# A change to a kernel

A Trainium2 kernel in raw Bass. Each change is traced through the code before it is run; then its result is given, and at the end why.

## The inputs

From the reference program:

~~~python
kernel_name = 'mk_adj_ffn_d1_adj_r2_5cd2df'
~~~

The reference program's inputs, by name, type and shape:

~~~text
x: float32 [8, 1024, 128]
adj: int32 [1024, 1024]
L0_gnn_Wq: float32 [128, 128]
L0_gnn_bq: float32 [128]
L0_gnn_Wk: float32 [128, 128]
L0_gnn_bk: float32 [128]
L0_gnn_Wv: float32 [128, 128]
L0_gnn_bv: float32 [128]
L0_gnn_Wo: float32 [128, 128]
L0_gnn_bo: float32 [128]
L0_gnn_gamma: float32 [128]
L0_gnn_beta: float32 [128]
L0_ffn_Wg: float32 [128, 8]
L0_ffn_bg: float32 [8]
L0_ffn_W1: float32 [8, 128, 256]
L0_ffn_b1: float32 [8, 256]
L0_ffn_W2: float32 [8, 256, 128]
L0_ffn_b2: float32 [8, 128]
~~~

## The kernel

This version passes the check below. Parts that the changes do not touch are left out, as marked.

~~~python
import collections
from contextlib import ExitStack
import numpy as np
import concourse.bass as bass
from concourse import mybir
F32 = mybir.dt.float32
BF16 = mybir.dt.bfloat16
I32 = mybir.dt.int32
U32 = mybir.dt.uint32
ALU = mybir.AluOpType
ACT = mybir.ActivationFunctionType
AXIS = mybir.AxisListType
P = 128
BATCH, SEQ, D = 8, 1024, 128
HEADS, DH = 4, 32
EXPERTS, HIDDEN = 8, 256
BLOCK = 512
TILES = BLOCK // P
TOKENS = BATCH * SEQ
BLOCKS = TOKENS // BLOCK
CHUNKS = SEQ // P
STEPS = BLOCKS * CHUNKS
SQUARES = BLOCK // DH
LN_EPS = 1e-5
SCORE_SCALE = 1.0 / float(np.sqrt(DH))
CLIP = 10.0 * float(np.sqrt(DH))
LAG = 2
E_RING = 3
PARTS = 12
PAIRS = [(a, b) for a in range(EXPERTS) for b in range(a + 1, EXPERTS)]
NP = len(PAIRS)
ROOM = TOKENS // P + 1
SPARE = NP * ROOM
ROW = 260
ID_AT = 2 * D
NOWHERE = 1 << 20
FFN_TILES = (TOKENS + NP * (P - 1)) // P
WAY_IN = HIDDEN + 2
WIDE = WAY_IN + HIDDEN
XT_RING, XN_RING, W_RING, H_RING, O_RING = 9, 3, 3, 3, 6
COPIED_ACT = 12
def sure(v):
    return (v + 1) * TILES - NP * (P - 1) // P
GROUPS = [(12, 0, sure(12)), (14, sure(12), sure(14)), (15, sure(14), FFN_TILES)]
REST = len(GROUPS) - 1
GROUP_OF = {at: g for g, (_, at, _) in enumerate(GROUPS)}
MASKED_AT = GROUPS[REST][1]
LONGEST = max(end - at for _, at, end in GROUPS)
SLOTS = FFN_TILES + 2
SPREAD = [0, 1, 4, 9, 15, 22, 32, 34]
SPAN = SPREAD[-1] + 1
LOWEST = -3.0e38
def code_of(a, b):
    return float(SPREAD[a] + SPREAD[b])
def need(eng, sem, value):
    if value > 0:
        eng.wait_ge(sem, value)
LATE = BLOCKS - 2
def is_block(u):
    return 0 <= u < BLOCKS
def done(u):
    return min(max(u + 1, 0), BLOCKS)
def graph_transformer_layer(nc, x, adjT, wqT, bq, wkT, bk, wvT, bv, woT, bo, gamma, beta,
                            wg, bg, w1, b1T, w2, b2, out):
    ctx = ExitStack()
    with ctx:
        def sb(name, shape, dt=F32):
            return ctx.enter_context(nc.sbuf_tensor(name, shape, dt))
        def sem(name):
            return ctx.enter_context(nc.semaphore(name))
        def sems(name, n):
            return [sem(f"{name}_{k}") for k in range(n)]
        def bank(name, shape):
            return ctx.enter_context(nc.psum_tensor(name, shape, F32))
        x_blocks = x.rearrange("b n d -> (b n) d").rearrange("(v t p) d -> v p t d", t=TILES, p=P)
        out_rows = out.rearrange("b n d -> (b n) d")
        sorted_tiles = nc.dram_tensor("sorted_rows", (SPARE + 1, P, ROW), F32).ap()
        sorted_rows = sorted_tiles.rearrange("a p d -> (a p) d")
        ident = sb("ident", [P, P])
        tri = sb("tri", [P, P], BF16)
        all_ones = sb("all_ones", [P, P], BF16)
# ... lines 82 to 91 left out
        W_Q, W_K, W_V, W_O = range(4)
# ... lines 93 to 105 left out
        b2_rep = sb("b2_rep", [P, EXPERTS, D])
        near = sb("near", [P, 6 * SEQ])
        near_u = near[:].bitcast(U32)
        x_in, xn = (near[:, k * SEQ:(k + 1) * SEQ].rearrange("p (a t d) -> p a t d", a=2, t=TILES) for k in (3, 4))
        xnT = near[:, 5 * SEQ:6 * SEQ].rearrange("p (a n) -> p a n", a=2)
        xnT_bo = sb("xnT_bo", [P, 4, BLOCK])
        q_last, k_last = sb("q_last", [P, BLOCK]), sb("k_last", [P, SEQ])
        v_last = sb("v_last", [P, CHUNKS, D])
        qT = [q_last[:], near[:, 0:BLOCK], near[:, BLOCK:2 * BLOCK]]
        kT = [near[:, SEQ:2 * SEQ], k_last[:]]
        v_sb = [near[:, 2 * SEQ:3 * SEQ].rearrange("p (c d) -> p c d", d=D), v_last[:]]
        e = sb("e", [P, E_RING, HEADS, BLOCK])
        ctx_part = sb("ctx_part", [P, PARTS, SQUARES, DH])
# ... lines 119 to 134 left out
        NG = len(GROUPS)
# ... lines 136 to 161 left out
        owner = sb("owner", [NP, NG, LONGEST])
        table = sb("table", [1, FFN_TILES, 4], I32)
        ln = {}
        both = {name: sb(f"ln13_{name}", [P, 2 * TILES, size])
                for name, size in (("mv", 3), ("minus", 1), ("var", 1), ("rstd", 1), ("shift", 1))}
        for n in ("1", "2", "3"):
            if n == "2":
                of = {name: sb(f"ln2_{name}", [P, TILES, size])
                      for name, size in (("mv", 3), ("minus", 1), ("var", 1), ("rstd", 1), ("shift", 1))}
            else:
                at = int(n) // 3 * TILES
                of = {name: both[name][:, at:at + TILES, :] for name in both}
            ln[n] = dict(stats=sb(f"ln{n}_stats", [P, TILES, 6]), **of,
                         s_stats=sem(f"ln{n}_stats_ready"), s_mv=sem(f"ln{n}_mv_ready"),
                         s_minus=sem(f"ln{n}_minus_ready"), s_var=sem(f"ln{n}_var_ready"),
                         s_rstd=sem(f"ln{n}_rstd_ready"), s_shift=sem(f"ln{n}_shift_ready"),
                         s_out=sem(f"ln{n}_out_ready"), name=n)
        scores_ps = bank("scores_ps", [P, HEADS, BLOCK])
        ctx_ps = bank("ctx_ps", [P, BLOCK])
        z_ps = bank("z_ps", [P, BLOCK])
        job_ps = [bank(f"job_ps{k}", [P, BLOCK]) for k in range(2)]
        def turned_x2_ps(v):
            return job_ps[1] if v < LATE - 2 else job_ps[0]
        def rank_ps(v):
            return job_ps[0] if v in (12, 14) else job_ps[1]
        def turned_ps(v):
            return job_ps[1] if v == 1 else job_ps[0]
        def k_ps(v):
            return job_ps[1] if v <= 1 else job_ps[0]
        def v_ps(v):
            return job_ps[1] if v == 1 else job_ps[0]
        def q_ps(v):
            return (ctx_ps, job_ps[1], job_ps[0])[min(v, 2)]
        table_ps = [job_ps[0]] + [job_ps[1]] * (len(GROUPS) - 1)
        twice_ps = table_ps[REST][:, 2 * P:2 * P + GROUPS[REST][2] - GROUPS[REST][1]]
        experts, part_flat = bound_mem[:, 0, :], bound_mem[:, 1, :]
        B2_SPAN = (EXPERTS - 1) * WIDE + D
        b2_pair = sb("b2_pair", [P, B2_SPAN])
        xt_at = [6 * SEQ + (k - XT_RING) * ROW for k in range(XT_RING)]
        e_flat = e[:].rearrange("p a b c -> p (a b c)")
        xT_at = [k * P for k in range(XN_RING)]
        hid_at = [xT_at[-1] + P + k * 4 * P for k in range(H_RING)]
        o_at = [hid_at[-1] + 4 * P + k * D for k in range(O_RING)]
        wc_at = [k * 2 * WAY_IN for k in range(W_RING)]
        x2b_at = [W_RING * 2 * WAY_IN + k * D for k in range(2)]
        x_loaded = sems("x_loaded", 2)
        post_loaded = sems("post_loaded", 2)
# ... lines 209 to 267 left out
        table_filled, table_ready = sem("table_filled"), sem("table_ready")
        xt_loaded = sems("xt_loaded", XT_RING)
        xt_filled = sem("xt_filled")
        xt_turned = sem("xt_turned")
        w_copied, w_copied_act = sem("w_copied"), sem("w_copied_act")
        hidden_pre = sem("hidden_pre")
        hidden_ready = sem("hidden_ready")
        y_ready = sem("y_ready")
        x2b_ready = sem("x2b_ready")
        o_ready = sem("o_ready")
        out_stored = sems("out_stored", XT_RING)
        both_minus, both_rstd = sem("both_minus_ready"), sem("both_rstd_ready")
        HALF0_D = CHUNKS // 2
        block = ctx.enter_context(nc.Block())
        @block.sync
        def _(sp):
            def row(ap, n, parts=P):
                return ap.rearrange("(a n) -> a n", a=1).to_broadcast([parts, n])
            def column(ap):
                return ap.rearrange("(p a) -> p a", a=1)
            def load_x(v):
                need(sp, ln["1"]["s_out"], v - 1)
                sp.dma_start(x_in[:, v % 2], x_blocks[v]).then_inc(x_loaded[v % 2], 16)
# ... lines 291 to 311 left out
            def load_post(v):
                need(sp, x2_ready, v - 1)
                sp.dma_start(x_post[:, v % 2], x_blocks[v]).then_inc(post_loaded[v % 2], 16)
# ... lines 315 to 332 left out
            sp.wait_ge(q_filled, BLOCKS)
            for i in range(FFN_TILES):
                if i in GROUP_OF:
                    g = GROUP_OF[i]
                    sp.wait_ge(table_ready, g + 1)
                    for k in range(3):
                        sp.wait_ge(scattered[k], 16 * TILES * len(range(k, GROUPS[g][0] + 1, 3)))
                if i == XT_RING:
                    load_post(BLOCKS - 1)
                at = sp.value_load(table[0:1, i, 0:1], min_val=0, max_val=SPARE * P)
                r = i % XT_RING
                need(sp, out_stored[r], 16 * (i // XT_RING))
                sp.dma_start(near[:, xt_at[r]:xt_at[r] + ROW], sorted_rows[bass.ds(at, P), :])\
                    .then_inc(xt_loaded[r], 16)
            for r in range(XT_RING):
                sp.wait_ge(out_stored[r], 16 * len(range(r, FFN_TILES, XT_RING)))
        @block.tensor
        def _(pe):
            def scores(s):
# ... lines 352 to 357 left out
                for h in range(HEADS):
                    rows_of = slice(DH * h, DH * (h + 1))
                    ins = pe.matmul(scores_ps[:, h, :], kT[u // 2 % 2][rows_of, j * P:(j + 1) * P],
                                    qT[u % 3][rows_of, :], start=True, stop=True)
                ins.then_inc(score_ready, 1)
            def context(s):
# ... lines 364 to 368 left out
                for h in range(HEADS):
                    rows_of = slice(DH * h, DH * (h + 1))
                    ins = pe.matmul(ctx_ps[rows_of, :], v_sb[u // 2 % 2][:, j, rows_of], e[:, s % E_RING, h, :],
                                    start=True, stop=True)
                ins.then_inc(ctx_ready, 1)
                if j == 0:
                    need(pe, z_turned, u)
                for h in range(HEADS):
                    rows_of = slice(DH * h, DH * (h + 1))
                    ins = pe.matmul(z_ps[rows_of, :], one_column[:, j, :], e[:, s % E_RING, h, :],
                                    start=j == 0, stop=j == CHUNKS - 1, skip_group_check=True)
                ins.then_inc(z_added, 1)
            def turn_xn(v):
                pe.wait_ge(ln["1"]["s_out"], v + 1)
                need(pe, one_hot_ready, done(v - 5))
                if v == 1:
                    pe.wait_ge(k_ready, 1)
                if v == 2:
                    pe.wait_ge(v_ready, 1)
                for t in range(TILES):
                    ins = pe.transpose(turned_ps(v)[:, t * P:(t + 1) * P], xn[:, v % 2, t, :], ident[:])
                ins.then_inc(xnT_filled, 1)
            def keys(v):
                if v == 0:
                    pe.wait_ge(xnT_ready, 1)
                    pe.wait_ge(bias_ready, 1)
                else:
                    pe.wait_ge(xnT_bo_ready, v + 1)
                pe.matmul(k_ps(v)[:], w_proj[:, W_K, :], xnT[:, v % 2, :], start=True, stop=True)\
                    .then_inc(k_filled, 1)
            def values(v):
                pe.wait_ge(k_ready, v + 1)
                if v == 0:
                    pe.wait_ge(xnT_bo_ready, 1)
                for t in range(TILES):
                    cols = slice(t * P, (t + 1) * P)
                    ins = pe.matmul(v_ps(v)[:, cols], xnT[:, v % 2, cols], w_proj[:, W_V, :], start=True, stop=True)
                ins.then_inc(v_filled, 1)
            def queries(v):
                need(pe, v_ready, v + 1 if v else 0)
                pe.matmul(q_ps(v)[:], w_proj[:, W_Q, :], xnT[:, v % 2, :], start=True, stop=True)\
                    .then_inc(q_filled, 1)
            def turn_xn2(v):
# ... lines 412 to 418 left out
                for t in range(TILES):
                    ins = pe.transpose(turned_x2_ps(v)[:, t * P:(t + 1) * P], x_rows[:, v % 3, t, 0:D], ident[:])
                ins.then_inc(xn2T_filled, 1)
            def gate(v):
                pe.wait_ge(xn2T_ready, v + 1)
                need(pe, q_ready, done(v + 4))
                if v == 0:
                    pe.wait_ge(gates_spread, 1)
                for t in range(TILES):
                    ins = pe.matmul(job_ps[0][:, t * SPAN:(t + 1) * SPAN], xn2T[:, t * P:(t + 1) * P], wg_sb[:],
                                    start=True, stop=True)
                ins.then_inc(gate_filled, 1)
            def rank(v):
                pe.wait_ge(one_hot_ready, v + 1)
                if v == 15:
                    pe.wait_ge(table_ready, 2)
                if rank_ps(v) is job_ps[1]:
                    need(pe, ln["2"]["s_out"], done(v if v == 13 else v + 1))
                to = rank_ps(v)[:, 0:(TILES + 1) * NP].rearrange("p (t n) -> p t n", n=NP)
                pe.matmul(to[:, 0:TILES, :], tri[:], one_hot[:], start=True, stop=False, skip_group_check=True)
                pe.matmul(to[:, TILES, :], all_ones[:], one_hot[:, TILES - 1, :], start=False, stop=False,
                          skip_group_check=True)
                for t in range(TILES - 1):
                    pe.matmul(to[:, t + 1:TILES + 1, :], all_ones[:],
                              one_hot[:, t:t + 1, :].to_broadcast([P, TILES - t, NP]),
                              start=False, stop=False, skip_group_check=True)
                if v == 0:
                    pe.wait_ge(ranks_begun, 1)
                before = first_rank[0:1] if v == 0 else totals[:, (v - 1) % 2]
                pe.matmul(to[:], one_row[:], before.to_broadcast([1, TILES + 1, NP]), start=False, stop=True,
                          skip_group_check=True).then_inc(rank_filled, 1)
            def project(v, tiles=range(TILES)):
                pe.wait_ge(ctxT_ready, v + 1)
                need(pe, ranks_ready, done(v - 1 if v == 14 else v - 2))
                if v <= LATE - 2:
                    need(pe, xn2T_ready, v)
                if v == 15:
                    pe.wait_ge(ln["2"]["s_out"], 15)
                pe.wait_ge(xnT_bo_ready, v + 1)
                for t in tiles:
                    cols = slice(t * P, (t + 1) * P)
                    pe.transpose(job_ps[1][:, cols], xnT_bo[:, v % 4, cols], ident[:])
                    ins = pe.matmul(job_ps[1][:, cols], ctxT[:, cols], w_proj[:, W_O, :], start=False, stop=True,
                                    skip_group_check=True)
                if TILES - 1 in tiles:
                    ins.then_inc(proj_filled, 1)
# ... lines 465 to 476 left out
                ins.then_inc(n_col_filled, 1)
            def ends(g):
                pe.wait_ge(t_col_ready, g + 1)
                pe.matmul(table_ps[g][0:NP, 8:9], tri_pairs[:], t_col[:, g:g + 1], start=True, stop=True)\
                    .then_inc(end_filled, 1)
            def lookup(g):
                n = GROUPS[g][2] - GROUPS[g][1]
                pe.wait_ge(owner_ready, g + 1)
                pe.wait_ge(row_of_ready, g + 1)
                to = table_ps[g][0:1, 16:16 + 4 * n].rearrange("a (k i) -> a k i", k=4)
                if g == REST:
                    pe.wait_ge(twice_own_ready, 1)
                    pe.matmul(twice_ps, all_ones[0:NP, :], twice_own[:, 0:n], start=True, stop=True)
                pe.matmul(to[:, 0, :], one_column[0:NP, 0, 0:1], row_of[:, g, 0:n], start=True, stop=True)
                for k in range(3):
                    ins = pe.matmul(to[:, 1 + k, :], offsets[:, k:k + 1], owner[:, g, 0:n], start=True, stop=True)
                ins.then_inc(table_filled, 1)
            def turn_tile(i):
                r = i % XT_RING
                pe.wait_ge(xt_loaded[r], 16 * (i // XT_RING + 1))
                need(pe, xt_turned, i - 1)
                if i == 0:
                    pe.wait_ge(clipped, STEPS)
                pe.transpose(scores_ps[:, 2 + i % 2, 0:P], near[:, xt_at[r]:xt_at[r] + D], ident[:])\
                    .then_inc(xt_filled, 1)
            def first_product(i):
                pe.wait_ge(xt_turned, i + 1)
                need(pe, hidden_ready, 4 * (i - 1))
                xT = e_flat[:, xT_at[i % XN_RING]:xT_at[i % XN_RING] + P]
                for k in range(4):
                    if k % 2 == 0:
                        if i < COPIED_ACT:
                            pe.wait_ge(w_copied_act, 2 * i + 1 + k // 2)
                        else:
                            pe.wait_ge(w_copied, 2 * (i - COPIED_ACT) + 1 + k // 2)
                    at = wc_at[i % W_RING] + k // 2 * WAY_IN + k % 2 * P
                    ins = pe.matmul(scores_ps[:, i % 2, k * P:(k + 1) * P], part_flat[:, at:at + P], xT,
                                    start=True, stop=True)
                ins.then_inc(hidden_pre, 1)
            ways_out = {}
            def load_ways_out(i):
                if i in GROUP_OF:
                    pe.wait_ge(table_ready, GROUP_OF[i] + 1)
                if i == 0:
                    pe.wait_ge(experts_loaded, 16 * 4)
                _, ways_out[i] = nc.values_load_multi_w_load_instructions(
                    table[0:1, i, 1:3], engines=(mybir.EngineType.PE,), min_val=0, max_val=(EXPERTS - 1) * WIDE,
                    skip_runtime_bounds_check_because="a tile has one pair or none, and these are its constants")
            def second_product(i):
                to = (ctx_ps, z_ps)[i % 2][:, 0:D]
                need(pe, o_ready, i - 1)
                if i == 0:
                    pe.wait_ge(ctx_turned, STEPS)
                if i == 1:
                    pe.wait_ge(z_turned, BLOCKS)
                for k in range(4):
                    pe.wait_ge(hidden_ready, 4 * i + k + 1)
                    h_at = hid_at[i % H_RING] + k * P
                    w_out = experts[:, WAY_IN + k % 2 * D:WAY_IN + k % 2 * D + (EXPERTS - 1) * WIDE + D]
                    ins = pe.matmul(to, e_flat[:, h_at:h_at + P], w_out[:, bass.ds(ways_out[i][k // 2], D)],
                                    start=k == 0, stop=k == 3)
                ins.then_inc(y_ready, 1)
            pe.wait_ge(ident_ready, 1)
            pe.wait_ge(proj_loaded, 16 * 8)
            pe.matmul(job_ps[1][:, 0:1], w_proj[:, W_O, :], bv_sb[:], start=True, stop=True).then_inc(bias_filled, 1)
            turn_xn(0)
            keys(0)
            queries(0)
            for u in range(BLOCKS):
                for j in range(CHUNKS):
                    s = u * CHUNKS + j
# ... lines 548 to 597 left out
            for k in range(SLOTS):
                if k < FFN_TILES:
                    turn_tile(k)
                if k < LAG:
# ... lines 602 to 606 left out
                if k == 12:
                    project(15)
                if k == 13:
                    rank(14)
                if k == 16:
                    columns(1)
                if k == 18:
                    ends(1)
                if k == 20:
                    turn_xn2(15)
                if k == 21:
                    lookup(1)
                if k == 23:
                    rank(15)
                if k == 24:
                    columns(2)
                if k == 26:
                    ends(2)
                if k == 29:
                    lookup(2)
                if k >= 2:
                    load_ways_out(k - 2)
                if 1 <= k <= FFN_TILES:
                    first_product(k - 1)
                if k == 2:
                    rank(13)
                if k == 11:
                    gate(14)
                if k == 21:
                    gate(15)
                if k >= 2:
                    second_product(k - 2)
                if k == 2:
                    project(14)
        @block.scalar
        def _(act):
            def exponentials(s):
                act.wait_ge(clipped, s + 1)
                every = e[:, s % E_RING]
                nc.scalar.activation(every, every, ACT.Exp, scale=SCORE_SCALE).then_inc(exp_done, 1)
            def normalise(l, v, dst, src):
                act.wait_ge(l["s_shift"], v + 1)
                for t in range(TILES):
                    ins = nc.scalar.activation(dst[:, t, :], src[:, t, :], ACT.Identity, bias=l["shift"][:, t, :],
                                               scale=l["rstd"][:, t, :])
                ins.then_inc(l["s_out"], 1)
            def normalise_x(v):
                need(act, xnT_filled, v - 1)
                normalise(ln["1"], v, xn[:, v % 2], x_in[:, v % 2])
            def normalise_proj(v):
                need(act, x2_ready, v)
                normalise(ln["2"], v, n2, job_ps[1][:].rearrange("p (t d) -> p t d", d=D))
            def normalise_x2(v):
                normalise(ln["3"], v, x_rows[:, v % 3, :, 0:D], x_rows[:, v % 3, :, D:2 * D])
            def drain_xnT(v):
                act.wait_ge(xnT_filled, v + 1)
                nc.scalar.activation(xnT[:, v % 2, :], turned_ps(v)[:], ACT.Copy).then_inc(xnT_ready, 1)
                need(act, proj_filled, done(v - 4))
                if v == 0:
                    act.wait_ge(bias_ready, 1)
                nc.scalar.activation(xnT_bo[:, v % 4, :], turned_ps(v)[:], ACT.Identity, bias=bo_all[:, 0:1])\
                    .then_inc(xnT_bo_ready, 1)
            def drain_k(v):
                act.wait_ge(k_filled, v + 1)
                need(act, clipped, CHUNKS * 2 * (v // 2 - 1))
                nc.scalar.activation(kT[v // 2 % 2][:, v % 2 * BLOCK:(v % 2 + 1) * BLOCK], k_ps(v)[:], ACT.Identity,
                                     bias=bk_sb[:, 0:1]).then_inc(k_ready, 1)
            def drain_v(v):
                act.wait_ge(v_filled, v + 1)
                need(act, ctx_ready, CHUNKS * 2 * (v // 2 - 1))
                nc.scalar.activation(v_sb[v // 2 % 2][:, v % 2 * TILES:(v % 2 + 1) * TILES, :],
                                     v_ps(v)[:].rearrange("p (t d) -> p t d", d=D), ACT.Copy).then_inc(v_ready, 1)
            def drain_q(v):
                act.wait_ge(q_filled, v + 1)
                need(act, clipped, CHUNKS * (v - 2))
                nc.scalar.activation(qT[v % 3], q_ps(v)[:], ACT.Identity, bias=bq_sb[:, 0:1])\
                    .then_inc(q_ready, 1)
            def drain_xn2T(v):
                act.wait_ge(xn2T_filled, v + 1)
                need(act, gate_filled, v)
                nc.scalar.activation(xn2T[:], turned_x2_ps(v)[:], ACT.Copy).then_inc(xn2T_ready, 1)
            def drain_turned(i):
                act.wait_ge(xt_filled, i + 1)
                need(act, hidden_pre, i - XN_RING + 1)
                at = xT_at[i % XN_RING]
                nc.scalar.activation(e_flat[:, at:at + P], scores_ps[:, 2 + i % 2, 0:P], ACT.Copy)\
                    .then_inc(xt_turned, 1)
            ways_in = {}
            def load_ways_in(i):
                if i in GROUP_OF:
                    act.wait_ge(table_ready, GROUP_OF[i] + 1)
                _, ways_in[i] = nc.values_load_multi_w_load_instructions(
                    table[0:1, i, 1:3], engines=(mybir.EngineType.Activation,), min_val=0,
                    max_val=(EXPERTS - 1) * WIDE,
                    skip_runtime_bounds_check_because="a tile has one pair or none, and these are its constants")
            def copy_weights(i):
                if i == 0:
                    act.wait_ge(clipped, STEPS)
                    act.wait_ge(experts_loaded, 16 * 4)
                need(act, y_ready, i - W_RING + 1)
                for k in range(2):
                    at = wc_at[i % W_RING] + k * WAY_IN
                    nc.scalar.activation(part_flat[:, at:at + WAY_IN], experts[:, bass.ds(ways_in[i][k], WAY_IN)],
                                         ACT.Copy).then_inc(w_copied_act, 1)
            def gelus(i):
                need(act, y_ready, i - H_RING + 1)
                act.wait_ge(hidden_pre, i + 1)
                for k in range(4):
                    bias_at = wc_at[i % W_RING] + k // 2 * WAY_IN + HIDDEN + k % 2
                    h_at = hid_at[i % H_RING] + k * P
                    nc.scalar.activation(e_flat[:, h_at:h_at + P], scores_ps[:, i % 2, k * P:(k + 1) * P], ACT.Gelu,
                                         bias=part_flat[:, bias_at:bias_at + 1]).then_inc(hidden_ready, 1)
            act.wait_ge(half_ready, 1)
            nc.scalar.activation(minus_one[:], minus_half[:], ACT.Copy, scale=2.0).then_inc(one_ready, 1)
            act.wait_ge(proj_loaded, 16 * 8)
            act.wait_ge(ident_ready, 1)
            normalise_x(0)
            drain_xnT(0)
            drain_k(0)
            drain_q(0)
            normalise_x(1)
            drain_v(0)
            for u in range(BLOCKS):
                for j in range(CHUNKS):
                    s = u * CHUNKS + j
                    exponentials(s)
                    if u == 0:
                        if j == 1:
                            drain_xnT(1)
                            normalise_x(2)
                        if j == 2:
# ... lines 738 to 767 left out
            for k in range(SLOTS):
                if k == 0:
                    act.wait_ge(z_added, STEPS - 1)
                if k == E_RING - 1:
                    act.wait_ge(z_added, STEPS)
                if k < FFN_TILES:
                    drain_turned(k)
                if k < COPIED_ACT:
                    load_ways_in(k)
                    copy_weights(k)
                if k == 5:
                    normalise_proj(14)
                if k == 9:
                    normalise_x2(14)
                if k == 11:
                    drain_xn2T(14)
                if k == 15:
                    normalise_proj(15)
                if k == 19:
                    normalise_x2(15)
                if k == 21:
                    drain_xn2T(15)
                if 1 <= k <= FFN_TILES:
                    gelus(k - 1)
        @block.vector
        def _(dve):
            def begin_statistics(l, v, src):
                need(dve, l["s_out"], v)
                for t in range(TILES):
                    ins = dve.bn_stats(l["stats"][:, t, :], src[:, t, :])
                ins.then_inc(l["s_stats"], 1)
            def end_statistics(l, v):
                dve.wait_ge(l["s_stats"], v + 1)
                for t in range(TILES):
                    ins = dve.bn_aggr(l["mv"][:, t, 0:2], l["stats"][:, t, :])
                ins.then_inc(l["s_mv"], 1)
                dve.wait_ge(l["s_mv"], v + 1)
                if v == 0:
                    dve.wait_ge(ident_ready, 1)
                dve.tensor_reduce(l["var"][:, :, 0], l["mv"][:, :, 1:3], AXIS.X, ALU.add).then_inc(l["s_var"], 1)
            def statistics(l, v, src):
                begin_statistics(l, v, src)
                end_statistics(l, v)
            def prepare_bound(half, c):
                dve.wait_ge(adj_loaded[2 * half + c // 4], 16)
                dve.tensor_scalar(bound[:, half, c, :], bound_i[:, half, c, :], 0.0, 2 * CLIP, ALU.not_equal, ALU.mult)\
                    .then_inc(bound_raw_d, 1)
                dve.wait_ge(bound_raw_d, c + 1)
                dve.tensor_scalar(bound[:, half, c, :], bound[:, half, c, :], CLIP, None, ALU.subtract)\
                    .then_inc(bound_d, 1)
            def clip(s):
# ... lines 819 to 823 left out
                need(dve, z_added, s - E_RING + 1)
                to = bound[:, u % 2, j:j + 1, :].to_broadcast([P, HEADS, BLOCK])
                dve.wait_ge(score_ready, s + 1)
                dve.scalar_tensor_tensor(out=e[:, s % E_RING], in0=scores_ps[:], scalar=-CLIP, in1=to,
                                         op0=ALU.max, op1=ALU.min).then_inc(clipped, 1)
            def turn(s):
                dve.wait_ge(ctx_ready, s + 1)
                u, j = divmod(s - PARTS, CHUNKS)
                if u >= 0:
                    need(dve, ctx_added, (CHUNKS - 1) * u + max(j, 1))
                dve.transpose(ctx_part[:, s % PARTS, :, :].rearrange("p a b -> p (a b)"), ctx_ps[:])\
                    .then_inc(ctx_turned, 1)
            def invert_sums(v):
                dve.wait_ge(z_added, CHUNKS * (v + 1))
                dve.transpose(z_part[:].rearrange("p a b -> p (a b)"), z_ps[:]).then_inc(z_turned, 1)
                dve.wait_ge(z_turned, v + 1)
                need(dve, ctx_scaled, CHUNKS // 2 * (v - 1))
                dve.reciprocal(z_inv[:, v % 2].rearrange("p k s a -> p s (k a)"), z_part[:, :, 0:CHUNKS])\
                    .then_inc(z_inverted, 1)
            def scale_last(j):
                at = (CHUNKS * (BLOCKS - 1) + j) % PARTS
                pair = ctx_part[:, at:at + 2]
                dve.wait_ge(z_inverted, BLOCKS)
                dve.wait_ge(ctx_turned, STEPS)
                dve.tensor_tensor(pair, pair, z_inv[:, (BLOCKS - 1) % 2, j:j + 2].to_broadcast([P, 2, SQUARES, DH]),
                                  ALU.mult).then_inc(last_scaled, 1)
            def add_last(j):
                v = BLOCKS - 1
                to, at = ctx_sum[:, v % 2], (CHUNKS * v + j) % PARTS
                dve.wait_ge(last_scaled, j // 2 + 1)
                if j == 1:
                    need(dve, ctxT_ready, v - 1)
                    first = ctx_part[:, at - 1]
                else:
                    dve.wait_ge(ctx_added, (CHUNKS - 1) * v + j - 1)
                    first = to
                dve.tensor_tensor(to, first, ctx_part[:, at], ALU.add).then_inc(ctx_added, 1)
            def turn_sum(v):
                dve.wait_ge(ctx_added, (CHUNKS - 1) * (v + 1))
                need(dve, proj_filled, v)
                dve.transpose(ctxT[:], ctx_sum[:, v % 2].rearrange("p a b -> p (a b)")).then_inc(ctxT_ready, 1)
# ... lines 865 to 895 left out
            def sum_biases(a):
                if a == 0:
                    dve.wait_ge(rows_loaded, 16 * 5)
                at, n = PAIRS.index((a, a + 1)), EXPERTS - 1 - a
                dve.tensor_tensor(b2_pair[:, at * D:(at + n) * D].rearrange("p (n d) -> p n d", d=D),
                                  b2_rep[:, a + 1:EXPERTS, :], b2_rep[:, a:a + 1, :].to_broadcast([P, n, D]),
                                  ALU.add).then_inc(b2_paired, 1)
            def count_rows(g):
                v = GROUPS[g][0]
                last = totals[:, v % 2, 0, :]
                dve.wait_ge(ranks_ready, v + 1)
                dve.tensor_tensor(n_row[:, g, :], last, first_rank[0:1, 0, :], ALU.subtract).then_inc(n_row_ready, 1)
# ... lines 908 to 938 left out
            def find_rows(g):
                one, n = slice(g, g + 1), GROUPS[g][2] - GROUPS[g][1]
                dve.wait_ge(owner_ready, g + 1)
                if g == REST:
                    dve.tensor_scalar(ahead_col[:], from_col[:, one], back_col[:, one], None, ALU.subtract)\
                        .then_inc(ahead_ready, 1)
                dve.tensor_scalar(row_in[:, g, 0:n], edge[:, 1, 0:n], from_col[:, one], back_col[:, one],
                                  ALU.add, ALU.min).then_inc(row_in_ready, 1)
                if g == REST:
                    dve.wait_ge(ahead_ready, 1)
                    dve.tensor_scalar(twice[:, 0:n], edge[:, 1, 0:n], ahead_col[:], 0.0, ALU.add, ALU.max)\
                        .then_inc(twice_ready, 1)
                dve.wait_ge(row_in_ready, g + 1)
                dve.scalar_tensor_tensor(out=row_of[:, g, 0:n], in0=row_in[:, g, 0:n], scalar=home[:],
                                         in1=owner[:, g, 0:n], op0=ALU.add, op1=ALU.mult).then_inc(row_of_ready, 1)
                if g == REST:
                    dve.wait_ge(twice_ready, 1)
                    dve.tensor_tensor(twice_own[:, 0:n], twice[:, 0:n], owner[:, g, 0:n], ALU.mult)\
                        .then_inc(twice_own_ready, 1)
                if g < REST:
                    dve.tensor_scalar(left_col[:, one], begin_col[:, one], -1.0, float(n), ALU.mult, ALU.add)\
                        .then_inc(left_ready, 1)
                    dve.wait_ge(left_ready, g + 1)
                    dve.scalar_tensor_tensor(out=fit_col[:, one], in0=left_col[:, one], scalar=0.0, in1=t_col[:, one],
                                             op0=ALU.max, op1=ALU.min).then_inc(fit_ready, 1)
                    dve.wait_ge(fit_ready, g + 1)
                    dve.tensor_tensor(done_col[:, g + 1:g + 2], done_col[:, one], fit_col[:, one], ALU.add)\
                        .then_inc(done_ready, 1)
            def write_table(g):
                at, end = GROUPS[g][1:]
                n = end - at
                dve.wait_ge(table_filled, g + 1)
                of = table_ps[g][0:1, 16:16 + 4 * n].rearrange("a (k i) -> a k i", k=4)
                dve.tensor_scalar(table[:, at:end, 0], of[:, 0, :], float(SPARE * P), None, ALU.add)
                if g == REST:
                    dve.tensor_scalar(mask[:, 0:n], twice_ps, row_number[:], float(NOWHERE), ALU.is_gt, ALU.mult)\
                        .then_inc(mask_ready, 1)
                dve.tensor_copy(table[:, at:end, 1:4].rearrange("a i k -> a k i"), of[:, 1:4, :])\
                    .then_inc(table_ready, 1)
            offsets_of = {}
            def load_offsets(i):
                if i in GROUP_OF:
                    dve.wait_ge(table_ready, GROUP_OF[i] + 1)
                first = 1 if i >= COPIED_ACT else 3
                _, loaded = nc.values_load_multi_w_load_instructions(
                    table[0:1, i, first:4], engines=(mybir.EngineType.DVE,), min_val=0, max_val=(EXPERTS - 1) * WIDE,
                    skip_runtime_bounds_check_because="a tile has one pair or none, and these are its constants")
                offsets_of[i] = [None] * (first - 1) + list(loaded)
            def copy_weights(i):
                need(dve, y_ready, i - W_RING + 1)
                for k in range(2):
                    at = wc_at[i % W_RING] + k * WAY_IN
                    dve.tensor_copy(part_flat[:, at:at + WAY_IN], experts[:, bass.ds(offsets_of[i][k], WAY_IN)])\
                        .then_inc(w_copied, 1)
            def add_bias(i):
                x2_at, at = xt_at[i % XT_RING] + D, x2b_at[i % 2]
                dve.wait_ge(xt_filled, i + 1)
                need(dve, o_ready, i - 1)
                if i == 0:
                    dve.wait_ge(b2_paired, EXPERTS - 1)
                dve.tensor_tensor(part_flat[:, at:at + D], near[:, x2_at:x2_at + D],
                                  b2_pair[:, bass.ds(offsets_of[i][2], D)], ALU.add).then_inc(x2b_ready, 1)
            def finish(i):
                dve.wait_ge(y_ready, i + 1)
                dve.wait_ge(x2b_ready, i + 1)
                if i >= O_RING:
                    dve.wait_ge(out_stored[(i - O_RING) % XT_RING], 16 * ((i - O_RING) // XT_RING + 1))
                at = o_at[i % O_RING]
                dve.tensor_tensor(e_flat[:, at:at + D], (ctx_ps, z_ps)[i % 2][:, 0:D],
                                  part_flat[:, x2b_at[i % 2]:x2b_at[i % 2] + D], ALU.add).then_inc(o_ready, 1)
            def statistics_x(v):
                dve.wait_ge(x_loaded[v % 2], 16 * (v // 2 + 1))
                statistics(ln["1"], v, x_in[:, v % 2])
            statistics_x(0)
            dve.wait_ge(bias_filled, 1)
            dve.scalar_tensor_tensor(out=bo_all[:], in0=job_ps[1][:, 0:1], scalar=float(CHUNKS), in1=bo_sb[:],
                                     op0=ALU.mult, op1=ALU.add).then_inc(bias_ready, 1)
            statistics_x(1)
            for c in range(HALF0_D):
                prepare_bound(0, c)
            for u in range(BLOCKS):
                for j in range(CHUNKS):
                    s = u * CHUNKS + j
                    clip(s)
                    if s >= LAG:
                        turn(s - LAG)
                    if s == 0:
                        statistics_x(2)
                    if u == 0 and j >= HALF0_D:
# ... lines 1028 to 1064 left out
            for k in range(SLOTS):
                if COPIED_ACT <= k < FFN_TILES:
                    copy_weights(k)
                if k == 1:
                    turn(STEPS - 2)
                    choose(13)
                if k == 2:
                    turn(STEPS - 1)
                    invert_sums(15)
                if k + 1 < FFN_TILES:
                    load_offsets(k + 1)
                if k == 2:
                    turn_sum(14)
                    place(13)
                if k == 3:
                    dve.wait_ge(proj_filled, 15)
                    statistics(ln["2"], 14, proj_rows)
                if k in (4, 5, 6):
                    scale_last(2 * k - 8)
                if k == 7:
                    dve.wait_ge(x2_ready, 15)
                    statistics(ln["3"], 14, x_rows[:, 14 % 3, :, D:2 * D])
                if k == 8:
                    scale_last(6)
                if k == 13:
                    dve.wait_ge(proj_filled, 16)
                    statistics(ln["2"], 15, proj_rows)
                if k >= 2:
                    add_bias(k - 2)
                if 5 <= k <= 9:
                    add_last(k - 4)
                if k == 9:
                    add_last(6)
                if k == 10:
                    add_last(7)
                    turn_sum(15)
                if k == 11:
                    choose(14)
                if k == 14:
                    place(14)
                    count_rows(1)
                if k == 16:
                    count_tiles(1)
                if k == 16:
                    dve.wait_ge(x2_ready, 16)
                    statistics(ln["3"], 15, x_rows[:, 15 % 3, :, D:2 * D])
                if k == 18:
                    find_owners(1)
                if k == 19:
                    find_rows(1)
                if k == 21:
                    write_table(1)
                    choose(15)
                if k == 23:
                    place(15)
                    count_rows(2)
                if k == 24:
                    count_tiles(2)
                if k == 26:
                    find_owners(2)
                if k == 27:
                    find_rows(2)
                if k == 29:
                    write_table(2)
                if k >= 2:
                    finish(k - 2)
        @block.gpsimd
        def _(pool):
            nc.gpsimd.memset(minus_half[:], -0.5).then_inc(half_ready, 1)
            nc.gpsimd.memset(ident[:], 0.0)
            for n in ("1", "2", "3"):
                nc.gpsimd.memset(ln[n]["mv"][:, :, 2:3], LN_EPS)
            nc.gpsimd.memset(one_row[:], 1.0)
            nc.gpsimd.memset(one_column[:], 0.0)
            nc.gpsimd.memset(tri[:], 1.0)
            nc.gpsimd.memset(tri_pairs[:], 1.0)
            nc.gpsimd.memset(pad_row[:], 0.0)
            nc.gpsimd.memset(wg_sb[:], 0.0)
            nc.gpsimd.memset(bg_row[:], LOWEST)
            nc.gpsimd.memset(x_rows[:, :, :, ID_AT:ROW], 0.0)
            nc.gpsimd.memset(done_col[:, 0:1], 0.0).then_inc(pool_cleared, 1)
            pool.wait_ge(pool_cleared, 1)
            nc.gpsimd.affine_select(out=ident[:], in_=ident[:], compare_op=ALU.not_equal, fill=1.0, base=0,
                                    pattern=[[-1, P]], channel_multiplier=1).then_inc(ident_ready, 1)
            def pool_consts():
                for k in range(CHUNKS):
# ... lines 1151 to 1178 left out
            def prepare_bound(half, c):
                n = c - HALF0_D if half == 0 else HALF0_D + c
                pool.wait_ge(adj_loaded[2 * half + c // 4], 16)
                nc.gpsimd.tensor_scalar(bound[:, half, c, :], bound_i[:, half, c, :], 0.0, -2 * CLIP, ALU.is_equal, ALU.mult)\
                    .then_inc(bound_raw_p, 1)
                pool.wait_ge(bound_raw_p, n + 1)
                nc.gpsimd.tensor_scalar(bound[:, half, c, :], bound[:, half, c, :], CLIP, None, ALU.add)\
                    .then_inc(bound_p, 1)
# ... lines 1187 to 1212 left out
            def scatter(v, tiles=range(TILES)):
                pool.wait_ge(slot_ready, v + 1)
                pool.wait_ge(ln["3"]["s_out"], v + 1)
                pool.wait_ge(id_ready, v + 1)
                for t in tiles:
                    nc.gpsimd.indirect_dma_start(
                        out=sorted_rows, out_offset=bass.IndirectOffsetOnAxis(ap=slot[:, v % 2, t:t + 1], axis=0),
                        in_=x_rows[:, v % 3, t, :], in_offset=None).then_inc(scattered[v % 3], 16)
# ... lines 1221 to 1231 left out
            def add_beta(v):
                pool.wait_ge(post_loaded[v % 2], 16 * (v // 2 + 1))
                nc.gpsimd.tensor_tensor(x_post[:, v % 2], x_post[:, v % 2], beta_row, ALU.add).then_inc(beta_added, 1)
            def scale(v, j):
                if j == 0:
                    pool.wait_ge(z_inverted, v + 1)
                    pool.wait_ge(ctx_turned, CHUNKS * (v + 1))
                at = (CHUNKS * v + j) % PARTS
                pair = ctx_part[:, at:at + 2]
                nc.gpsimd.tensor_tensor(pair, pair, z_inv[:, v % 2, j:j + 2].to_broadcast([P, 2, SQUARES, DH]),
                                        ALU.mult).then_inc(ctx_scaled, 1)
            def add_context(v, j):
                to, at = ctx_sum[:, v % 2], (CHUNKS * v + j) % PARTS
                pool.wait_ge(ctx_scaled, CHUNKS // 2 * v + j // 2 + 1)
                if j == 1:
                    need(pool, ctxT_ready, v - 1)
                    first = ctx_part[:, at - 1]
                else:
                    pool.wait_ge(ctx_added, (CHUNKS - 1) * v + j - 1)
                    first = to
                nc.gpsimd.tensor_tensor(to, first, ctx_part[:, at], ALU.add).then_inc(ctx_added, 1)
            def mask_id(i):
                r, of = i % XT_RING, i - MASKED_AT
                if of == 0:
                    pool.wait_ge(mask_ready, 1)
                pool.wait_ge(xt_loaded[r], 16 * (i // XT_RING + 1))
                id_u = near_u[:, xt_at[r] + ID_AT:xt_at[r] + ID_AT + 1]
                nc.gpsimd.tensor_tensor(id_u, id_u, mask[:, of:of + 1], ALU.add).then_inc(id_masked, 1)
            def store(i):
                pool.wait_ge(o_ready, i + 1)
                need(pool, id_masked, i - MASKED_AT + 1)
                r = i % XT_RING
                at, id_at = o_at[i % O_RING], xt_at[r] + ID_AT
                nc.gpsimd.indirect_dma_start(
                    out=out_rows, out_offset=bass.IndirectOffsetOnAxis(ap=near_u[:, id_at:id_at + 1], axis=0),
                    in_=e_flat[:, at:at + D], in_offset=None, bounds_check=TOKENS - 1, oob_is_err=False)\
                    .then_inc(out_stored[r], 16)
            root(ln["1"], 0)
# ... lines 1270 to 1322 left out
            for k in range(SLOTS):
# ... lines 1324 to 1327 left out
                if k == 4:
                    add_residual(14)
                if k == 8:
                    scatter(13, (2, 3))
                if k == 7:
                    root(ln["3"], 14)
                if k == 9:
                    add_beta(15)
                if k == 13:
                    root(ln["2"], 15)
                if k == 15:
                    add_residual(15)
                if k == 16:
                    root(ln["3"], 15)
                if k in (17, 18):
                    scatter(14, (0, 1) if k == 17 else (2, 3))
                if k in (24, 25):
                    scatter(15, (2 * k - 48, 2 * k - 47))
                if MASKED_AT <= k - 1 < FFN_TILES:
                    mask_id(k - 1)
                if k >= 2:
                    store(k - 2)
def kernel(x, adj, L0_gnn_Wq, L0_gnn_bq, L0_gnn_Wk, L0_gnn_bk, L0_gnn_Wv, L0_gnn_bv, L0_gnn_Wo, L0_gnn_bo,
           L0_gnn_gamma, L0_gnn_beta, L0_ffn_Wg, L0_ffn_bg, L0_ffn_W1, L0_ffn_b1, L0_ffn_W2, L0_ffn_b2):
    import concourse.bacc as bacc
    from concourse.bass_utils import run_bass_kernel_spmd
    laid = dict(x=x, adjT=np.asarray(adj).T, wqT=np.asarray(L0_gnn_Wq).T, bq=L0_gnn_bq,
                wkT=np.asarray(L0_gnn_Wk).T, bk=L0_gnn_bk, wvT=np.asarray(L0_gnn_Wv).T, bv=L0_gnn_bv,
                woT=np.asarray(L0_gnn_Wo).T, bo=L0_gnn_bo, gamma=L0_gnn_gamma, beta=L0_gnn_beta,
                wg=L0_ffn_Wg, bg=L0_ffn_bg, w1=L0_ffn_W1,
                b1T=np.asarray(L0_ffn_b1).reshape(EXPERTS * 2, P).T, w2=L0_ffn_W2, b2=L0_ffn_b2)
    nc = bacc.Bacc("TRN2", target_bir_lowering=False, num_devices=1)
    arrays, args = {}, []
    for name, value in laid.items():
        a = np.ascontiguousarray(value)
        arrays[f"in_{name}"] = a
        args.append(nc.dram_tensor(f"in_{name}", a.shape, mybir.dt.from_np(a.dtype), kind="ExternalInput").ap())
    out = nc.dram_tensor("out", (BATCH, SEQ, D), F32, kind="ExternalOutput").ap()
    graph_transformer_layer(nc, *args, out)
    results = run_bass_kernel_spmd(nc, [arrays], core_ids=[0])
    return results.results[0]["out"]
~~~

## The check

Each version is built for the chip and then run in the instruction-level simulator with its race detector on. The run must end, and the outputs must be finite and agree with the reference within bounds. A version can fail by a data race, a semaphore race, a deadlock, NaN or inf, wrong values, a read of memory that it has not written, or a refusal by the build. The simulator fills memory that was never written with NaN and refuses most reads of bytes that still belong to an earlier tile.

## Change 1, to the kernel above

~~~diff
--- before.py
+++ after.py
@@ -37,7 +37,8 @@
 FFN_TILES = (TOKENS + NP * (P - 1)) // P
 WAY_IN = HIDDEN + 2
 WIDE = WAY_IN + HIDDEN
-XT_RING, XN_RING, W_RING, H_RING, O_RING = 9, 3, 3, 3, 6
+XT_RING, XN_RING, W_RING, H_RING, O_RING = 9, 4, 5, 4, 6
+FIRST, SECOND = 2, 4
 COPIED_ACT = 12
 def sure(v):
     return (v + 1) * TILES - NP * (P - 1) // P
@@ -46,7 +47,7 @@
 GROUP_OF = {at: g for g, (_, at, _) in enumerate(GROUPS)}
 MASKED_AT = GROUPS[REST][1]
 LONGEST = max(end - at for _, at, end in GROUPS)
-SLOTS = FFN_TILES + 2
+SLOTS = FFN_TILES + SECOND
 SPREAD = [0, 1, 4, 9, 15, 22, 32, 34]
 SPAN = SPREAD[-1] + 1
 LOWEST = -3.0e38
@@ -182,6 +183,12 @@
         job_ps = [bank(f"job_ps{k}", [P, BLOCK]) for k in range(2)]
         def turned_x2_ps(v):
             return job_ps[1] if v < LATE - 2 else job_ps[0]
+        def turned_tile_ps(i):
+            return scores_ps[:, 2 + i % 2, 0:P]
+        def hidden_ps(i, k):
+            return scores_ps[:, i % 2, k * P:(k + 1) * P]
+        def y_ps(i):
+            return (ctx_ps, z_ps)[i % 2][:, 0:D]
         def rank_ps(v):
             return job_ps[0] if v in (12, 14) else job_ps[1]
         def turned_ps(v):
@@ -497,7 +504,7 @@
                 need(pe, xt_turned, i - 1)
                 if i == 0:
                     pe.wait_ge(clipped, STEPS)
-                pe.transpose(scores_ps[:, 2 + i % 2, 0:P], near[:, xt_at[r]:xt_at[r] + D], ident[:])\
+                pe.transpose(turned_tile_ps(i), near[:, xt_at[r]:xt_at[r] + D], ident[:])\
                     .then_inc(xt_filled, 1)
             def first_product(i):
                 pe.wait_ge(xt_turned, i + 1)
@@ -510,7 +517,7 @@
                         else:
                             pe.wait_ge(w_copied, 2 * (i - COPIED_ACT) + 1 + k // 2)
                     at = wc_at[i % W_RING] + k // 2 * WAY_IN + k % 2 * P
-                    ins = pe.matmul(scores_ps[:, i % 2, k * P:(k + 1) * P], part_flat[:, at:at + P], xT,
+                    ins = pe.matmul(hidden_ps(i, k), part_flat[:, at:at + P], xT,
                                     start=True, stop=True)
                 ins.then_inc(hidden_pre, 1)
             ways_out = {}
@@ -523,7 +530,7 @@
                     table[0:1, i, 1:3], engines=(mybir.EngineType.PE,), min_val=0, max_val=(EXPERTS - 1) * WIDE,
                     skip_runtime_bounds_check_because="a tile has one pair or none, and these are its constants")
             def second_product(i):
-                to = (ctx_ps, z_ps)[i % 2][:, 0:D]
+                to = y_ps(i)
                 need(pe, o_ready, i - 1)
                 if i == 0:
                     pe.wait_ge(ctx_turned, STEPS)
@@ -624,18 +631,18 @@
                     ends(2)
                 if k == 29:
                     lookup(2)
-                if k >= 2:
-                    load_ways_out(k - 2)
-                if 1 <= k <= FFN_TILES:
-                    first_product(k - 1)
+                if k >= SECOND:
+                    load_ways_out(k - SECOND)
+                if 0 <= k - FIRST < FFN_TILES:
+                    first_product(k - FIRST)
                 if k == 2:
                     rank(13)
                 if k == 11:
                     gate(14)
                 if k == 21:
                     gate(15)
-                if k >= 2:
-                    second_product(k - 2)
+                if k >= SECOND:
+                    second_product(k - SECOND)
                 if k == 2:
                     project(14)
         @block.scalar
@@ -689,7 +696,7 @@
                 act.wait_ge(xt_filled, i + 1)
                 need(act, hidden_pre, i - XN_RING + 1)
                 at = xT_at[i % XN_RING]
-                nc.scalar.activation(e_flat[:, at:at + P], scores_ps[:, 2 + i % 2, 0:P], ACT.Copy)\
+                nc.scalar.activation(e_flat[:, at:at + P], turned_tile_ps(i), ACT.Copy)\
                     .then_inc(xt_turned, 1)
             ways_in = {}
             def load_ways_in(i):
@@ -714,7 +721,7 @@
                 for k in range(4):
                     bias_at = wc_at[i % W_RING] + k // 2 * WAY_IN + HIDDEN + k % 2
                     h_at = hid_at[i % H_RING] + k * P
-                    nc.scalar.activation(e_flat[:, h_at:h_at + P], scores_ps[:, i % 2, k * P:(k + 1) * P], ACT.Gelu,
+                    nc.scalar.activation(e_flat[:, h_at:h_at + P], hidden_ps(i, k), ACT.Gelu,
                                          bias=part_flat[:, bias_at:bias_at + 1]).then_inc(hidden_ready, 1)
             act.wait_ge(half_ready, 1)
             nc.scalar.activation(minus_one[:], minus_half[:], ACT.Copy, scale=2.0).then_inc(one_ready, 1)
@@ -787,8 +794,8 @@
                     normalise_x2(15)
                 if k == 21:
                     drain_xn2T(15)
-                if 1 <= k <= FFN_TILES:
-                    gelus(k - 1)
+                if 0 <= k - FIRST < FFN_TILES:
+                    gelus(k - FIRST)
         @block.vector
         def _(dve):
             def begin_statistics(l, v, src):
@@ -1004,7 +1011,7 @@
                 if i >= O_RING:
                     dve.wait_ge(out_stored[(i - O_RING) % XT_RING], 16 * ((i - O_RING) // XT_RING + 1))
                 at = o_at[i % O_RING]
-                dve.tensor_tensor(e_flat[:, at:at + D], (ctx_ps, z_ps)[i % 2][:, 0:D],
+                dve.tensor_tensor(e_flat[:, at:at + D], y_ps(i),
                                   part_flat[:, x2b_at[i % 2]:x2b_at[i % 2] + D], ALU.add).then_inc(o_ready, 1)
             def statistics_x(v):
                 dve.wait_ge(x_loaded[v % 2], 16 * (v // 2 + 1))
@@ -1089,8 +1096,8 @@
                 if k == 13:
                     dve.wait_ge(proj_filled, 16)
                     statistics(ln["2"], 15, proj_rows)
-                if k >= 2:
-                    add_bias(k - 2)
+                if k >= SECOND:
+                    add_bias(k - SECOND)
                 if 5 <= k <= 9:
                     add_last(k - 4)
                 if k == 9:
@@ -1126,8 +1133,8 @@
                     find_rows(2)
                 if k == 29:
                     write_table(2)
-                if k >= 2:
-                    finish(k - 2)
+                if k >= SECOND:
+                    finish(k - SECOND)
         @block.gpsimd
         def _(pool):
             nc.gpsimd.memset(minus_half[:], -0.5).then_inc(half_ready, 1)
@@ -1345,8 +1352,8 @@
                     scatter(15, (2 * k - 48, 2 * k - 47))
                 if MASKED_AT <= k - 1 < FFN_TILES:
                     mask_id(k - 1)
-                if k >= 2:
-                    store(k - 2)
+                if k >= SECOND:
+                    store(k - SECOND)
 def kernel(x, adj, L0_gnn_Wq, L0_gnn_bq, L0_gnn_Wk, L0_gnn_bk, L0_gnn_Wv, L0_gnn_bv, L0_gnn_Wo, L0_gnn_bo,
            L0_gnn_gamma, L0_gnn_beta, L0_ffn_Wg, L0_ffn_bg, L0_ffn_W1, L0_ffn_b1, L0_ffn_W2, L0_ffn_b2):
     import concourse.bacc as bacc
~~~

### Trace

1. The diff, in order.
 - Constants: XN_RING 3→4, W_RING 3→5, H_RING 3→4. New FIRST=2, SECOND=4. These move `xT_at`, `hid_at`, `o_at` in `e_flat`, and `wc_at`, `x2b_at` in `part_flat`.
 - SLOTS becomes FFN_TILES + 4.
 - `turned_tile_ps`, `hidden_ps`, `y_ps` name PSUM slices of `scores_ps`, `ctx_ps`, `z_ps`. They are used in `turn_tile`, `first_product`, `second_product`, `drain_turned`, `gelus`, `finish`.
 - TensorE: `first_product(k - FIRST)`, `load_ways_out` and `second_product` at k - SECOND.
 - ScalarE: `gelus(k - FIRST)`.
 - VectorE: `add_bias`, `finish` at k - SECOND.
 - GpSimd: `store(k - SECOND)`.

2. PSUM helpers. For i=0, 1, 90, `turned_tile_ps` gives banks 2, 3, 2 of `scores_ps`; `hidden_ps` gives banks 0, 1, 0; `y_ps` gives ctx_ps, z_ps, ctx_ps. These equal the old expressions. Operand kinds are unchanged, so engine legality is too.

3. Layout of `e_flat`. The tensor holds 3·4·512 = 6144 elements, 2048 per e slot. `xT_at` = 0, 128, 256, 384; `hid_at` = 512, 1024, 1536, 2048; `o_at` starts at 2560 and ends at 3328. It fits, with no overlap among the rings. The fourth hidden slot, 2048–2559, now lies in e slot 1. Is that slot still read by attention? Step 127 uses 127 % 3 = 1, so `context(127)` reads it. ScalarE first writes 2048 in `gelus(3)`, at k=5, and at k == E_RING - 1 = 2 it has done `act.wait_ge(z_added, STEPS)`. The increment of `z_added` follows both sets of matmuls, and the Trainium skill's TensorE page states that matmuls complete in program order. Closed by that wait. At k=0 and 1 only xT 0–255 is written, in slot 0; step 126 was its last user, covered by `z_added` ≥ 127.

4. Layout of `part_flat`. `wc_at` = 0, 516, 1032, 1548, 2064; the ring ends at 2580; `x2b_at` = 2580, 2708; the end is 2836. The allocation of `bound_mem` is left out, but `experts` is its sibling row and is sliced to (8-1)·514 + 514 = 4098 elements at least (WAY_IN 258 + 3598 + the 256 past it), so 2836 fits. The region was the odd half of `bound`, as far as the copy waits suggest. Could the wider ring hit a late `clip`? `copy_weights(0)` waits `clipped` ≥ 128. `add_bias(0)` waits `xt_filled` ≥ 1, and `turn_tile(0)` waited `clipped` ≥ 128 first. Every write comes after the last clip.

5. Ring reuse, xT. `drain_turned(i)` has `need(act, hidden_pre, i - XN_RING + 1)`. For i=4 it needs 1, so `first_product(0)` has finished reading slot 0; for i=90 it needs 87, which covers tile 86. Right for a ring of 4.

6. Ring reuse, weights. Both copies need `y_ready` ≥ i - 4. Tile 5 needs 1: `second_product(0)` is done, which waited `hidden_ready` for all four gelus of tile 0, the last readers of the bias columns in that slot. At the handoff tile 12 (VectorE) uses slot 2, last held by tile 7; it needs 8, which covers tile 7. `first_product(12)` waits `w_copied` ≥ 1, then 2. The count base is unaltered.

7. Ring reuse, hidden. `gelus(4)` needs `y_ready` ≥ 1; `gelus(90)` needs 87, tile 86. The slot was read by that tile's second product. Closed. PSUM hidden bank: `first_product(i)` needs `hidden_ready` ≥ 4(i-1), so tile i-2's bank is drained. The turned bank has `xt_turned` ≥ i-1.

8. Output and input rings with the longer lag. y bank: `second_product(i)` needs `o_ready` ≥ i-1, so `finish(i-2)` has read it. The two x2b slots need the same. For i=0 and 1 the waits `ctx_turned` ≥ 128 and `z_turned` ≥ 16 stand. `finish(6)` waits `out_stored[0]` ≥ 16, from `store(0)` at GpSimd slot 4, while `finish(6)` is in slot 10. A reload of `near` for tile 9 waits `out_stored[0]` ≥ 16. That store followed `o_ready` 1, hence `x2b_ready` 1 and the reading of the row. `mask_id(33)` stays at slot 34; its tile is loaded after `store(24)`, slot 28. `store(33)` waits `id_masked` ≥ 1 and runs at slot 37. No slot is overwritten early.

9. Does the new skew make a cycle? At slot k ScalarE's copy needs `second_product(k-5)`, TensorE slot k-1. That needs `gelus(k-5)`, ScalarE slot k-3, and `finish(k-7)`, VectorE slot k-3. `gelus(k-2)` in ScalarE slot k needs `first_product(k-2)`, TensorE slot k, which needs the drain of tile k-2 and `gelus(k-4)`, slot k-2. VectorE `finish(k-4)` needs TensorE slot k; GpSimd `store(k-4)` needs VectorE slot k. All point backwards or across one slot in one direction.

10. The fixed-slot jobs. Slot 2: TensorE runs `first_product(0)`, `rank(13)`, `project(14)`; VectorE's `choose(13)` was in slot 1, and `turn_sum(14)`, then `place(13)` in slot 2 feed `project(14)`. `first_product(0)` needs ScalarE slot 0 only. Slot 11: `gate(14)` needs `drain_xn2T(14)`, placed ahead of `gelus(9)`; before it ScalarE needs `y_ready` ≥ 7 for `copy_weights(11)`, TensorE slot 10. `choose(14)` then follows on VectorE. Slot 7: `x2_ready` 15 comes from GpSimd slot 4 through ScalarE slot 5, neither needing VectorE slot 7. The bodies of `choose`, `place`, `root`, `add_residual` are left out, but their slots are unchanged, and stores now lag further behind them.

11. Table groups. sure(12) = 52 - 27 = 25, sure(14) = 33, FFN_TILES = 91. `load_offsets(25)` sits in slot 24, after `write_table(1)` in slot 21; `load_offsets(33)` in slot 32, after slot 29. `load_ways_out(25)` moves later, to slot 29. Bias offsets are held for tiles k-4 to k+1, six instead of four values, plus two copy offsets. That is small growth in registers; the allocator's limit is not printed.

12. The end. SLOTS = 95, k reaches 94: `second_product(90)`, `finish(90)`, `store(90)` run; `first_product(90)` and `gelus(90)` at k=92. `k - 1 < FFN_TILES` still lets `mask_id(90)` run at k=91. All 91 tiles are stored, so the final waits on `out_stored` are met.

13. Weighing. Every enlarged ring has a guard written with its own constant, and the deeper skew leaves the slot graph acyclic. The riskiest new access is `gelus(3)` writing 2048–2559 of `e_flat`, inside the last attention slot; `act.wait_ge(z_added, STEPS)` at k=2 closes it. Residual doubt lies in register pressure and left-out layout. The forecast is a pass.

Verdict before the run: it passes the check (chance of passing: 88 in 100).

### Result

The version passed the check. It also gave the right result on a Trainium2 chip.

## Why change 1 passed

A near version failed with a data race:

~~~text
PsumBankConflict: PSUM bank conflict (core 0): Activation READ(scores_ps) and the earlier PE WRITE(scores_ps) both use PSUM bank 3, partitions 0-31, and nothing orders them: the earlier instruction is PE instruction #2002 and engine Activation is only synchronized with PE instructions through #1997.
Prior Instruction I-4191 :  PE Matmult wait:S[xt_loaded_1]>=16 out=[dt.float32@scores_ps_set+1664:[[2048, 128], [1, 128]]] in=[dt.float32@ident_set:[[128, 128], [1, 128]], dt.float32@near_set+4064:[[6144, 128], [1, 128]]] start_tensor_calc=True stop_tensor_calc=True is_transpose=True tile_size=(128, 128) tile_position=(0, 0)  update:S[xt_filled]++1
[cut]
~~~

From that version to this one:

~~~diff
--- before.py
+++ after.py
@@ -40,5 +40,4 @@
 XT_RING, XN_RING, W_RING, H_RING, O_RING = 9, 4, 5, 4, 6
 FIRST, SECOND = 2, 4
-TURNED_RING, HIDDEN_RING, Y_RING = 4, 3, 4
 COPIED_ACT = 12
 def sure(v):
@@ -186,10 +185,9 @@
             return job_ps[1] if v < LATE - 2 else job_ps[0]
         def turned_tile_ps(i):
-            return scores_ps[:, HIDDEN_RING, i % TURNED_RING * P:(i % TURNED_RING + 1) * P]
+            return scores_ps[:, 2 + i % 2, 0:P]
         def hidden_ps(i, k):
-            return scores_ps[:, i % HIDDEN_RING, k * P:(k + 1) * P]
+            return scores_ps[:, i % 2, k * P:(k + 1) * P]
         def y_ps(i):
-            at = i % Y_RING // 2 * D
-            return (ctx_ps, z_ps)[i % 2][:, at:at + D]
+            return (ctx_ps, z_ps)[i % 2][:, 0:D]
         def rank_ps(v):
             return job_ps[0] if v in (12, 14) else job_ps[1]
@@ -504,5 +502,5 @@
                 r = i % XT_RING
                 pe.wait_ge(xt_loaded[r], 16 * (i // XT_RING + 1))
-                need(pe, xt_turned, i - TURNED_RING + 1)
+                need(pe, xt_turned, i - 1)
                 if i == 0:
                     pe.wait_ge(clipped, STEPS)
@@ -511,5 +509,5 @@
             def first_product(i):
                 pe.wait_ge(xt_turned, i + 1)
-                need(pe, hidden_ready, 4 * (i - HIDDEN_RING + 1))
+                need(pe, hidden_ready, 4 * (i - 1))
                 xT = e_flat[:, xT_at[i % XN_RING]:xT_at[i % XN_RING] + P]
                 for k in range(4):
@@ -534,5 +532,5 @@
             def second_product(i):
                 to = y_ps(i)
-                need(pe, o_ready, i - Y_RING + 1)
+                need(pe, o_ready, i - 1)
                 if i == 0:
                     pe.wait_ge(ctx_turned, STEPS)
~~~

It could most easily have broken where TensorE fills a `scores_ps` bank that ScalarE is still draining. `turned_tile_ps` alternates banks with `2 + i % 2`, and `turn_tile` keeps `need(pe, xt_turned, i - 1)`, so the previous drain from that bank, tile i-2, has finished. Tile i-1 may still be draining, but from the other bank.

The near version put every turned tile in bank `HIDDEN_RING` = 3, in four 128-column strips, and waited only `i - TURNED_RING + 1`. For tile 1 that is -2, so `need` emits no wait. The message shows it: the write waits `xt_loaded_1`, and its offset 1664 = 3·512 + 128 is tile 1's strip in bank 3. The Activation read is likely `drain_turned(0)` on columns 0–127 of that bank. The bytes are disjoint but the bank is shared.

The rule comes from the message and from the Trainium skill's PSUM page: different engines' accesses are kept apart by bank and quadrant, not by address.

The near `y_ps` has the same weakness: `second_product(2)` would need `o_ready` ≥ -1, so it could write `ctx_ps` beside `finish(0)`'s read (not run). Here `need(pe, o_ready, i - 1)` prevents it. The larger SBUF rings hold because each guard uses its own ring constant.

The trace in hindsight. The forecast was right. Step 7 decided it: "The turned bank has `xt_turned` ≥ i-1", with step 8 doing the same for the y banks; step 13 instead ranked the `e_flat` write riskiest, which step 3 closes correctly.

Step 4 is false in "(8-1)·514 + 514 = 4098": the sum is 3598 + 514 = 4112. The 2836 used still fits.

The size of `bound_mem` in step 4 and the bodies behind `place`, `root` and `add_residual` in step 10 rest on left-out lines. The pass settles the register doubt of step 11 and the layout doubt of step 4 for this version.

To carry over. When a change re-rings PSUM tiles shared by TensorE and a draining engine, count the ring in banks rather than column strips, and check that the producer's wait covers the last drain from that bank.
